# A change to a kernel

A Trainium2 kernel in raw Bass. Each change is traced through the code before it is run; then its result is given, and at the end why.

## The inputs

From the reference program:

~~~python
kernel_name = 'mk_gnn_ffn_d1_gnn_r8_8d9202'
~~~

The reference program's inputs, by name, type and shape:

~~~text
x: float32 [6250, 256]
src: int32 [206250]
dst: int32 [206250]
L0_gnn_W: float32 [256, 256]
L0_gnn_b: float32 [256]
L0_gnn_prelu_a: float32 [256]
L0_ffn_Wr: float32 [256, 8]
L0_ffn_br: float32 [8]
L0_ffn_W1: float32 [8, 256, 512]
L0_ffn_b1: float32 [8, 512]
L0_ffn_W2: float32 [8, 512, 256]
L0_ffn_b2: float32 [8, 256]
L0_ffn_gamma: float32 [256]
L0_ffn_beta: float32 [256]
~~~

## The kernel

This version passes the check below. Parts that the changes do not touch are left out, as marked.

~~~python
import itertools
from contextlib import ExitStack
import concourse.bass as bass
from concourse import mybir
ALU = mybir.AluOpType
ACT = mybir.ActivationFunctionType
AXX = mybir.AxisListType.X
F32 = mybir.dt.float32
F32R = mybir.dt.float32r
BF16 = mybir.dt.bfloat16
I32 = mybir.dt.int32
U32 = mybir.dt.uint32
ds = bass.ds
P = 128
LN_EPS = 1e-5
CAPACITY_FACTOR = 1.25
TOP_K = 2
# ... lines 18 to 24 left out
SG = GROUPS // STEPS
# ... lines 26 to 33 left out
def edge_columns(E):
    assert RANGE % (2 * SC) == 0
# ... lines 36 to 38 left out
def gnn_ffn_kernel(nc, a, out, E):
    x, src, dst, pairs = a["x"], a["src"], a["dst"], a["pairs"]
    N, D = out.shape
    NX, _, F = a["W1"].shape
    T = -(-N // P)
    REST = N - (T - 1) * P
    KD, KF = D // P, F // P
# ... lines 46 to 50 left out
    assert GROUPS == 1 << GROUP_BITS and NCUT * T <= 512
# ... lines 52 to 62 left out
    CAP = float(-(-N * CAPACITY_FACTOR // NX))
    GT = 3
    NG = (T - 1) // GT
# ... lines 66 to 70 left out
    assert COUNT_AT + GROUPS == T
    assert FIX_ENDS[-1] == HELD and FIX_ENDS[HELD - 1] < FIRST
    ROOT = float(D) ** 0.5
    WARM = (12, 12, 8)
    CF = TOP_K * KF
    assert T % 4 == 1 and T == NG * GT + 1 and NG % 2 == 0
    assert T * P << POS_BITS < 1 << 24 and COLS % SEGS == 0 and SEG <= 256 and SEGS * USED % SC == 0
    assert HSTEPS % 2 == 0 and STEPS % 2 == 0 and KEYS <= 512 and MID <= 256
    assert CUTS == (WINDOWS[0][0], WINDOWS[1][0], WINDOWS[0][1], WINDOWS[2][0], WINDOWS[1][1], WINDOWS[2][1]) and CUTS[0] == 0 and CUTS[-1] == GN
    x1_dram = nc.dram_tensor("x1_dram", (T * P, D), F32, kind="Internal").ap()
    h_table = nc.dram_tensor("h_table", (T * P, 2 * D), F32, kind="Internal").ap()
    with ExitStack() as ctx:
        def sb(name, shape, dt=F32):
            return ctx.enter_context(nc.sbuf_tensor(name, shape, dt))
        def sem(name):
            return ctx.enter_context(nc.semaphore(name))
        x_parts = [(0, 4), (4, 12), (12, 24), (24, 36), (36, T)]
        ident = sb("ident", [P, P])
# ... lines 89 to 95 left out
        dinv = sb("dinv", [P, T])
        eps = sb("eps", [P, 1])
        neg_half = sb("neg_half", [P, 1])
        bias_bc = sb("bias_bc", [P, D])
        slope_bc = sb("slope_bc", [P, D])
        gamma_bc = sb("gamma_bc", [P, D])
        beta_bc = sb("beta_bc", [P, D])
# ... lines 103 to 108 stand in the diff
        row_i = sb("row_i", [ROWS, 1], I32)
        row_g = sb("row_g", [ROWS, 1], I32)
        row_j = sb("row_j", [ROWS, 1], I32)
        row_key = sb("row_key", [ROWS, 1])
        row_is = sb("row_is", [ROWS, CPG])
        first_key = sb("first_key", [ROWS, T])
        unsorted = sb("unsorted", [P, 1])
# ... lines 116 to 155 left out
        route = sb("route", [1, 12, NX])
        route_ix = sb("route_ix", [1, 8], U32)
        zmean = sb("zmean", [P, KD])
        wts = sb("wts", [P, TOP_K])
        b1e = sb("b1e", [P, TOP_K, KF])
# ... lines 161 to 165 left out
        assert nc.sbuf_base <= TAB_AT, (nc.sbuf_base, TAB_AT)
        def tenants(at, end=REGION_END):
            place_at = [at]
            def take(name, shape, dt=F32):
# ... lines 170 to 174 left out
                assert place_at[0] <= end
# ... lines 176 to 228 left out
        x1f, zf, zb, x1b = (room(n, [P, 2, GT, D]) for n in ("x1f", "zf", "zb", "x1b"))
        pre = room("pre", [P, GT, D])
        res = room("res", [P, 2, D])
        b2e = room("b2e", [P, TOP_K, D])
        b2w = room("b2w", [P, D])
# ... lines 234 to 237 left out
        banks = [ctx.enter_context(nc.psum_tensor(f"bank{i}", [P, 512], F32)) for i in range(8)]
        h_ps, turn_ps, deg = banks[0:2], banks[2:4], banks[4]
        cum_ps, off_ps, flag_ps = banks[5], banks[6], banks[7]
        adj_ps, acc, zsum, rt_ps = banks[0:SG], banks[4:6], banks[6], banks[7]
# ... lines 242 to 251 left out
        weights_in = sem("weights_in")
# ... lines 253 to 319 left out
        dst_free = sem("dst_free")
        rows_in = [sem(f"rows_in{u}") for u in range(U)]
        loc_ready = sem("loc_ready")
        onehot_ready = sem("onehot_ready")
        slot_free = sem("slot_free")
        zsum_ready = sem("zsum_ready")
        rt = sem("rt")
# ... lines 327 to 333 stand in the diff
        x1_in = [sem(f"x1_in{k}") for k in range(2)]
        shift_ready = sem("shift_ready")
        z_made = sem("z_made")
        prep = sem("prep")
        z_turned = sem("z_turned")
        zh_kept = sem("zh_kept")
        zl_kept = sem("zl_kept")
        h1_made = sem("h1_made")
        g_made = sem("g_made")
        gl_made = sem("gl_made")
        y_made = sem("y_made")
        norm = sem("norm")
        pow_ready = sem("pow_ready")
        done = sem("done")
        res_stored = sem("res_stored")
# ... lines 349 to 359 stand in the diff
        def hold(eng, semaphore, value):
            eng.wait_ge(semaphore, value)
            eng.sem_inc(held, 1)
        def tile(buf, t):
            return buf[:, ds(t, 1), :].rearrange("p o d -> p (o d)")
        def high_part(t):
            return tab[:, t, 0:D]
# ... lines 367 to 370 left out
        def tab_made(eng):
            eng.wait_ge(lo_made, T - HELD)
            eng.wait_ge(lo_fixed, HELD)
        def is_dense(eng):
            eng.wait_ge(flag_ready, 1)
            return eng.value_load(flag[0:1, 0:1], min_val=0, max_val=EDGES + CPG * T * ROWS) == 0
        def by_runs(eng):
            eng.wait_ge(runs_flag_ready, 1)
            return eng.value_load(runs_flag[0:1, 0:1], min_val=0, max_val=EDGES + P * SEGS) == 0
        def block_edges(eng, d):
            return (eng.value_load(table[0:1, 0, ds(d, 1)], min_val=0, max_val=EDGES),
                    eng.value_load(table[0:1, 1, ds(d, 1)], min_val=1, max_val=MAXB),
# ... lines 383 to 396 stand in the diff
            sp.dma_start(dst_all[:, 0:COLS], dst[0:EDGES].rearrange("(p c) -> p c", p=P)).then_inc(edges_in, 16)
            with nc.allow_non_contiguous_dma(reason="the edge after each partition's last, once"):
                sp.dma_start(dst_all[:, COLS:COLS + 1], dst[COLS:COLS + EDGES].rearrange("(p c) -> p c", p=P)[:, 0:1]).then_inc(edges_in, 16)
            sp.dma_start(W[:, :, 1:D + 1], a["W"].rearrange("(k p) n -> p k n", p=P)).then_inc(w_in, 16)
# ... lines 401 to 406 stand in the diff
            with sp.If(is_dense(sp)):
                sp.wait_ge(acc_ready, T)
            with sp.Else():
                tab_made(sp)
                sp.dma_start(dst_gen[:, :], dst[0:EDGES].rearrange("(p c) -> p c", p=P)).then_inc(g_dst_in, 16)
                sp.dma_start(h_table.rearrange("(t p) d -> p t d", p=P), tab[:, :, :].bitcast(F32)).then_inc(h_stored, 16)
                sp.wait_ge(table_ready, 1)
                with sp.Fori(0, T) as d:
                    start, n, first = block_edges(sp, d)
                    with sp.Fori(0, n) as j:
                        b = first + j
                        at = nc.s_assert_within(start + j * BATCH, 0, EDGES, skip_runtime_bounds_check_because="a block's last batch starts before its last edge")
                        def edges(t, lo, hi):
                            return t[ds(at, BATCH)].rearrange("(p u) -> p u", u=U)[:, lo:hi]
                        for h, (lo, hi) in enumerate(PARTS):
                            sp.wait_ge(slot_free, b * U + hi)
                            sp.dma_start(src_ix[h][:, :], edges(src, lo, hi)).then_inc(src_in[h], 16)
# ... lines 424 to 430 stand in the diff
                sp.wait_ge(res_stored, t * 16 + 16)
                sp.sem_inc(res_free, 1)
            with sp.Fori(0, T // 2) as i:
                for k in range(2):
                    store(i * 2 + k, k, P)
            store(T - 1, 0, REST)
        @block.gpsimd
        def _(pool):
            g = nc.gpsimd
            pool.sem_inc(x1_out, 2)
            pool.sem_inc(prep, 2 * PREP)
            for buf, value in ((ident[:, :], 0.0), (eps[:, :], LN_EPS), (ones[:, :], 1.0), (W[:, :, 0:1], -1.0 / (D * ROOT))):
                g.memset(buf, value).then_inc(first_consts, 1)
            pool.wait_ge(first_consts, N_FIRST - 1)
            g.affine_select(out=ident[:, :], in_=ident[:, :], compare_op=ALU.not_equal, fill=1.0, base=0,
# ... lines 446 to 465 left out
            def load_tile(d, k):
                g.dma_start(xin[:, k, :], x[ds(d * P, P), :]).then_inc(tile_in[k], 16)
# ... lines 468 to 471 left out
            def add_bias(d):
                hold(pool, low_kept, d + 3)
                pool.wait_ge(epi, d * EPI + (EPI + 1))
                g.tensor_tensor(low_b[:, :], low[:, :], bias_bc[:, :], ALU.add).then_inc(low_biased, 1)
            def store_x1(d, k):
                hold(pool, epi, d * EPI + (2 * EPI + 4))
                g.dma_start(x1_dram[ds(d * P, P), :], x1[:, k, :]).then_inc(x1_stored[k], 16)
            def finish_x1(k, stored):
                hold(pool, x1_stored[k], stored)
                pool.sem_inc(x1_out, 1)
            def add_z(d, k, n):
                hold(pool, zsum_done, d + 2)
                pool.wait_ge(epi, d * EPI + 3 * EPI)
                g.tensor_tensor(zacc[0:n, :], zacc[0:n, :], zst[0:n, k, :], ALU.add).then_inc(zsum_done, 1)
            def load_x1():
                for k in range(2):
                    g.dma_start(x1f[:, k, :, :], x1_group(k, GT)).then_inc(x1_in[k], 16)
            with pool.If(is_dense(pool)):
                def load_edges(d, k):
                    hold(pool, raw_free, d + 1)
                    g.tensor_copy(edge_ix[k][:, :], starts[:, ds(d, 1)]).then_inc(edge_ix_ready, 1)
                    hold(pool, edge_ix_ready, d + 1)
# ... lines 494 to 498 left out
                def add_loop(d, k):
                    hold(pool, bank_kept, d * (STEPS * SG) + (STEPS * SG + SG))
                    own = adj[k][:, ds(d * P, P)]
                    g.tensor_tensor(own, own.bitcast(F32), ident[:, :], ALU.add).then_inc(loop_added, 1)
# ... lines 503 to 532 left out
                with pool.Fori(0, T // 2 - 2) as i:
# ... lines 534 to 539 left out
            with pool.Else():
# ... lines 541 to 545 left out
                def gathers(d, nodes):
                    load_tile(d, 0)
                    _, n, first = block_edges(pool, d)
                    with pool.Fori(0, n) as j:
                        b = first + j
                        for h, (lo, hi) in enumerate(PARTS):
                            pool.wait_ge(src_in[h], (b + 1) * 16)
                            for u in range(lo, hi):
                                hold(pool, slot_free, b * U + (u + 1))
# ... lines 555 to 562 left out
                with pool.Fori(0, T - 1) as d:
# ... lines 564 to 568 left out
            def bc(row, n):
                return row[:, :].rearrange("p (o d) -> p o d", o=1).to_broadcast([P, n, D])
            def prepare(gr, k, n, ahead):
                hold(pool, done, gr * (2 * GT) + 2 * GT)
                hold(pool, z_made, gr * GT + n)
                g.tensor_tensor(zb[:, k, 0:n, :], zf[:, k, 0:n, :], bc(b2w, n), ALU.add).then_inc(prep, 1)
                g.tensor_tensor(x1b[:, k, 0:n, :], x1f[:, k, 0:n, :], bc(beta_bc, n), ALU.add).then_inc(prep, 1)
                if ahead:
                    hold(pool, prep, gr * PREP + 3 * PREP)
                    g.dma_start(x1f[:, k, 0:ahead, :], x1_group(gr + 2, ahead)).then_inc(x1_in[k], 16)
# ... lines 579 to 588 stand in the diff
                    power(gr * GT + m)
                prepare(gr + 2, k, n, ahead)
            with pool.Fori(0, NG // 2 - 2) as i:
                for k in range(2):
                    powers_and_next(i * 2 + k, k, GT, GT)
            powers_and_next(NG - 4, 0, GT, 1)
            powers_and_next(NG - 3, 1, GT, 0)
            powers_and_next(NG - 2, 0, 1, 0)
            for t in range((NG - 1) * GT, T):
                power(t)
        @block.vector
        def _(dve):
# ... lines 601 to 611 left out
            dve.sem_inc(zl_kept, KD)
            dve.sem_inc(gl_made, 2)
            dve.sem_inc(norm, 2 * NORM)
            dve.sem_inc(done, 4 * GT)
            def x_stats(tiles):
                for t in tiles:
# ... lines 618 to 621 left out
            def x_variance(tiles):
                settled()
                for t in tiles:
# ... lines 625 to 629 left out
            step(v.scalar_tensor_tensor(out=mark[1][:, :], in0=dst_all[:, 0:COLS], scalar=float(1 << POS_BITS), in1=position[:, :],
                                        op0=ALU.mult, op1=ALU.add))
            dve.wait_ge(w_mean, 1)
            for k in range(KD):
                v.scalar_tensor_tensor(out=W[:, k, 1:D + 1], in0=cum_ps[:, 0:D], scalar=-1.0 / D, in1=W[:, k, 1:D + 1],
                                       op0=ALU.mult, op1=ALU.add).then_inc(w_centred, 1)
            dve.wait_ge(rise_made, 1)
            settled()
            step(v.scalar_tensor_tensor(out=mark[0][:, :], in0=rise[:, :], scalar=0.0, in1=mark[1][:, :], op0=ALU.is_gt, op1=ALU.mult))
# ... lines 639 to 645 left out
            v.tensor_scalar(over_run[:, :], runs[:, :, USED], 0.0, None, ALU.is_gt, ALU.add, accum_out=overfull[:, :]).then_inc(found, 1)
# ... lines 647 to 664 left out
            def one_hot(hot, numbers, values):
                n, c = hot.shape[1], hot.shape[2]
                return v.tensor_tensor(hot, numbers, values.rearrange("p (o c) -> p o c", o=1).to_broadcast([P, n, c]), ALU.is_equal)
            among = pro[0]
            with dve.If(by_runs(dve)):
                for c in range(RSTEPS):
# ... lines 671 to 679 left out
                    v.tensor_tensor(hot_run[k], hot_run[k], by_pair(2), ALU.mult).then_inc(ones_ready, 1)
                    if c:
                        x_stats(dve_tiles[c - 1:c])
            with dve.Else():
                pro[0] = among
                x_stats(dve_tiles[0:RSTEPS - 1])
                def degree_step(c, k):
                    dve.wait_ge(counted, c + 1)
                    one_hot(hot_src[:, k, :, :], iota_src[:, :, :], low7[:, ds(c * SC, SC)]).then_inc(ones_ready, 1)
                    one_hot(hot_blk[k], iota_src[:, 0:T, :], high[:, ds(c * SC, SC)]).then_inc(ones_ready, 1)
# ... lines 690 to 710 left out
            v.tensor_scalar(deg_loop[:, :], deg_sb[:, :], 1.0, None, ALU.add).then_inc(deg_kept, 1)
            def root_of(lo, hi):
                v.scalar_tensor_tensor(out=scale[:, lo:hi], in0=xmv[:, lo:hi, 1], scalar=LN_EPS, in1=deg_loop[:, lo:hi],
                                       op0=ALU.add, op1=ALU.mult).then_inc(root_in, 1)
# ... lines 715 to 721 left out
            v.tensor_scalar(first_key[:, :], block_key[:, :], row_key[:, :], None, ALU.add).then_inc(decoded, 1)
# ... lines 723 to 734 left out
            v.tensor_scalar(width[:, :, :], width[:, :, :], float(P), None, ALU.is_gt, ALU.add, accum_out=lost[:, :]).then_inc(lost_made, 1)
# ... lines 736 to 741 left out
            v.tensor_scalar(starts[:, :], pick[:, 0, :], 2.0, None, ALU.mult).then_inc(starts_ready, 1)
# ... lines 743 to 758 left out
            def low_of(t):
                dve.wait_ge(hi_made, t - HELD + 1)
                v.scalar_tensor_tensor(out=low_part(t), in0=h_ps[t % 2][:, 1:D + 1], scalar=scale[:, t:t + 1],
                                       in1=high_part(t).bitcast(F32), op0=ALU.mult, op1=ALU.subtract).then_inc(lo_made, 1)
            def fix_low(t):
                dve.wait_ge(hi_fixed, t + 1)
                v.scalar_tensor_tensor(out=low_part(t), in0=unscaled(t), scalar=scale[:, t:t + 1],
                                       in1=high_part(t).bitcast(F32), op0=ALU.mult, op1=ALU.subtract).then_inc(lo_fixed, 1)
            def last_tiles(between):
# ... lines 768 to 778 left out
                dve.wait_ge(weights_in, N_WEIGHTS)
            def x1_sum(d, k, alone):
# ... lines 781 to 784 left out
                v.scalar_tensor_tensor(out=agg[:, :], in0=acc[k][:, 0:D], scalar=dinv[:, ds(d, 1)], in1=low_b[:, :],
                                       op0=ALU.mult, op1=ALU.add).then_inc(epi, 1)
                x1_slope(e)
            def x1_slope(e):
                dve.wait_ge(epi, e + 1)
                v.scalar_tensor_tensor(out=neg[:, :], in0=agg[:, :], scalar=0.0, in1=slope_bc[:, :], op0=ALU.min, op1=ALU.mult).then_inc(epi, 1)
                dve.wait_ge(epi, e + 2)
                v.scalar_tensor_tensor(out=agg[:, :], in0=agg[:, :], scalar=0.0, in1=neg[:, :], op0=ALU.max, op1=ALU.add).then_inc(epi, 1)
            def x1_stats(d, k, alone, loaded):
# ... lines 794 to 797 left out
                v.tensor_tensor(x1[:, k, :], xin[:, k, :], agg[:, :], ALU.add).then_inc(epi, 1)
# ... lines 799 to 802 left out
            def x1_norm(d, k, alone):
                e = d * EPI + 2 * EPI
                hold(dve, sd2_made, d * 2 + 2)
                v.reciprocal(rstd[:, ds(d, 1)], sd[:, 0:1]).then_inc(epi, 1)
                dve.wait_ge(epi, e + 7)
                dve.wait_ge(zsum_done, d + (1 + alone))
                v.tensor_scalar(zst[:, k, :], x1[:, k, :], mvb[:, 0:1], rstd[:, ds(d, 1)], ALU.subtract, ALU.mult).then_inc(epi, 1)
            with dve.If(is_dense(dve)):
                def decode(b, k, loaded):
# ... lines 812 to 816 left out
                    v.scalar_tensor_tensor(out=place_row[:, :], in0=blk_i[:, :], scalar=float(-P), in1=source, op0=ALU.mult, op1=ALU.add).then_inc(decoded, 1)
                    v.scalar_tensor_tensor(out=wide[:, :], in0=target, scalar=float(T), in1=blk_i[:, :], op0=ALU.mult, op1=ALU.add).then_inc(decoded, 1)
                    dve.wait_ge(decoded, b * 4 + 4)
                    dve.sem_inc(raw_free, 1)
                    v.tensor_scalar(key_row[:, :], wide[:, :], first_key[:, ds(b, 1)], float(MID), ALU.add, ALU.min).then_inc(decoded, 1)
# ... lines 822 to 857 left out
                between = {}
# ... lines 859 to 879 left out
                v.scalar_tensor_tensor(out=neg[:, :], in0=acc[0][:, D:2 * D], scalar=dinv[:, T - 1:T], in1=bias_bc[:, :],
                                       op0=ALU.mult, op1=ALU.add).then_inc(last_low, 1)
                dve.wait_ge(last_low, 1)
                v.scalar_tensor_tensor(out=agg[:, :], in0=acc[0][:, 0:D], scalar=dinv[:, T - 1:T], in1=neg[:, :],
                                       op0=ALU.mult, op1=ALU.add).then_inc(epi, 1)
# ... lines 885 to 890 left out
                v.tensor_scalar(zst[:, 0, :], x1[:, 0, :], mvb[:, 0:1], rstd[:, T - 1:T], ALU.subtract, ALU.mult).then_inc(epi, 1)
                dve.wait_ge(sd2_made, (T - 1) * 2 + 2)
            with dve.Else():
# ... lines 894 to 896 left out
                v.tensor_copy(ident_r[:, :], ident[:, :]).then_inc(consts, 1)
# ... lines 898 to 929 left out
                gstep(v.scalar_tensor_tensor(out=span[:, 0:1], in0=span[:, 0:1], scalar=BIG, in1=span[:, 1:2], op0=ALU.add, op1=ALU.min))
# ... lines 931 to 933 left out
                gstep(v.tensor_scalar(over[:, :], batch_starts[:, :], span[:, 2:3], None, ALU.is_lt, ALU.add, accum_out=span[:, 3:4]))
                gsettled()
                gstep(v.tensor_scalar(span[:, 3:4], span[:, 3:4], 1.0, None, ALU.max))
                assert gs[0] == G_SPAN
# ... lines 938 to 942 left out
                with dve.Fori(0, T) as d:
                    _, n, first = block_edges(dve, d)
                    with dve.Fori(0, n) as j:
# ... lines 946 to 948 left out
                        v.tensor_scalar(dst_loc[:, :], dst_ix[:, :], block_node[:, ds(d, 1)], None, ALU.subtract).then_inc(loc_ready, 1)
# ... lines 950 to 958 left out
            v.scalar_tensor_tensor(out=shift[:, :], in0=mean[:, :], scalar=-1.0, in1=rstd[:, :], op0=ALU.mult, op1=ALU.mult).then_inc(shift_ready, 1)
            rs = [0]
            def rstep(ins):
                rs[0] += 1
                ins.then_inc(rt, 1)
            def rsettled():
                dve.wait_ge(rt, rs[0])
            def row(i, n=NX):
# ... lines 967 to 970 left out
            rstep(v.tensor_scalar(zmean[:, :], zsum[:, 0:KD], 1.0 / N, None, ALU.mult))
            dve.wait_ge(rt_pe, 1)
            rstep(v.scalar_tensor_tensor(out=row(0), in0=rt_ps[0:1, 0:NX], scalar=-1.0, in1=br[:, :], op0=ALU.mult, op1=ALU.subtract))
            rsettled()
            rstep(v.tensor_reduce(cell(0), row(0), AXX, ALU.min))
            assert rs[0] == ROUTE_EXP[0]
            dve.wait_ge(rt_act, 1)
            rstep(v.reciprocal(cell(2), cell(1)))
            rsettled()
            rstep(v.tensor_scalar(row(2), row(10), cell(2), float(N), ALU.mult, ALU.mult))
            rstep(v.tensor_scalar(row(1), row(10), cell(2), None, ALU.mult))
            rsettled()
            rstep(v.reciprocal(row(3), row(2)))
            rsettled()
            rstep(v.tensor_scalar(row(4), row(3), CAP, 1.0, ALU.mult, ALU.min))
            rsettled()
            rstep(v.scalar_tensor_tensor(out=row(5), in0=row(1), scalar=-1.0, in1=row(4), op0=ALU.mult, op1=ALU.mult))
            rsettled()
            rstep(v.tensor_reduce(cell(3), row(5), AXX, ALU.min))
            assert rs[0] == ROUTE_EXP[1]
            dve.wait_ge(rt_act, 2)
            rstep(v.max(row(7), row(6)))
            rsettled()
            rstep(v.max_index(route_ix[:, :], row(7), row(6)))
            assert rs[0] == ROUTE_IX
            rstep(v.reciprocal(cell(5), cell(4)))
            rsettled()
            rstep(v.tensor_scalar(row(9, TOP_K), row(7, TOP_K), cell(5), -1.0, ALU.mult, ALU.mult))
            assert rs[0] == ROUTE_EXP[2]
            dve.wait_ge(rt_act, 3)
            rstep(v.reciprocal(cell(7), cell(6)))
            rsettled()
            rstep(v.tensor_scalar(row(11, TOP_K), row(10, TOP_K), cell(7), None, ALU.mult))
            assert rs[0] == ROUTE_W
# ... lines 1005 to 1016 stand in the diff
                t = g * GT + m
                e = t * NORM + 2 * NORM
                dve.wait_ge(y_made, t + (2 * GT + 1))
                dve.wait_ge(prep, g * PREP + (2 * PREP + 1))
                dve.wait_ge(done, t * 2 + (2 * GT + 2))
                v.tensor_tensor(pre[:, m, :], y_ps[(k * GT + m) % 2][:, 0:D], zb[:, k, m, :], ALU.add).then_inc(norm, 1)
                hold(dve, norm, e + 1)
                v.bn_stats(stf[:, m, :], pre[:, m, :]).then_inc(norm, 1)
                hold(dve, norm, e + 2)
                v.bn_aggr(mvf[:, m, :], stf[:, m, :]).then_inc(norm, 1)
                dve.wait_ge(norm, e + 3)
                v.tensor_scalar(vare[:, ds(t, 1)], mvf[:, m, 1:2], LN_EPS, None, ALU.add).then_inc(norm, 1)
            def out_end(g, k, m):
                t = g * GT + m
                v.scalar_tensor_tensor(out=pre[:, m, :], in0=pre[:, m, :], scalar=mvf[:, m, 0:1], in1=gamma_bc[:, :],
                                       op0=ALU.subtract, op1=ALU.mult).then_inc(done, 1)
                dve.wait_ge(pow_ready, t + 1)
                dve.wait_ge(done, t * 2 + (4 * GT + 1))
                dve.wait_ge(prep, g * PREP + (2 * PREP + 2))
                dve.wait_ge(res_free, t + 1)
                v.scalar_tensor_tensor(out=res[:, (k * GT + m) % 2, :], in0=pre[:, m, :], scalar=rstdf[:, ds(t, 1)], in1=x1b[:, k, m, :],
                                       op0=ALU.mult, op1=ALU.add).then_inc(done, 1)
            def output(g, k, n):
                out_stats(g, k, 0)
                for m in range(1, n):
                    out_stats(g, k, m)
# ... lines 1043 to 1062 stand in the diff
                    split_g(i * 2 + (k + 1), 1 - k, GT * P)
                    split_z(i * 2 + (k + 2), k, GT * P)
                    output(i * 2 + k, k, GT)
            split_g(NG - 1, 1, GT * P)
            split_z(NG, 0, P)
            output(NG - 2, 0, GT)
            split_g(NG, 0, P)
            output(NG - 1, 1, GT)
            output(NG, 0, 1)
        @block.scalar
        def _(act):
# ... lines 1074 to 1076 left out
            act.sem_inc(zh_kept, KD)
# ... lines 1078 to 1101 left out
            def tile_step(t, then=None):
# ... lines 1103 to 1119 left out
                if t == KEY_AT:
                    act.wait_ge(iota_made, 3)
                    s.copy(iota_key[:, :, :], iota_wide[:, :].rearrange("p (n o) -> p n o", o=1).to_broadcast([P, KEYS, PAIR])).then_inc(key_made, 1)
# ... lines 1123 to 1126 left out
            def last_tiles(between):
                for t in range(SPLIT, T):
                    tile_step(t, between.get(t))
            def keep_low(d, k):
                act.wait_ge(acc_ready, d + 1)
                act.wait_ge(low_biased, d + 1)
                s.activation(low[:, :], acc[k][:, D:2 * D], ACT.Copy, scale=dinv[:, ds(d, 1)]).then_inc(low_kept, 1)
            def deviation(d):
                act.wait_ge(epi, d * EPI + (2 * EPI + 6))
                s.copy(mean[:, ds(d, 1)], mvb[:, 0:1]).then_inc(sd2_made, 1)
                s.activation(sd[:, 0:1], mvb[:, 1:2], ACT.Sqrt, bias=eps[:, :]).then_inc(sd2_made, 1)
            with act.If(is_dense(act)):
# ... lines 1139 to 1166 left out
                with act.Fori(0, (T - 5) // 2) as i:
# ... lines 1168 to 1177 left out
            with act.Else():
                last_tiles({})
                with act.Fori(0, T) as d:
                    keep_low(d, 0)
                    deviation(d)
            def exponents(i, out, in_, n, least, total_at):
                act.wait_ge(rt, ROUTE_EXP[i])
                s.activation(route[0:1, out, 0:n], route[0:1, in_, 0:n], ACT.Exp, bias=least, scale=-1.0,
                             accum_out=route[0:1, 8, total_at:total_at + 1]).then_inc(rt_act, 1)
            def normalise_again(g, k, n, loaded, first=0):
                act.wait_ge(x1_in[k], loaded)
                act.wait_ge(z_turned, g + 1)
                act.wait_ge(prep, g * PREP + PREP)
                for m in range(first, n):
                    t = g * GT + m
                    s.activation(zf[:, k, m, :], x1f[:, k, m, :], ACT.Identity, scale=rstd[:, ds(t, 1)], bias=shift[:, ds(t, 1)]).then_inc(z_made, 1)
            def keep_z(g, k, n):
                act.wait_ge(z_turned, g + 3)
                for q in range(KD):
                    s.copy(zTh[:, k, q, 0:n], zt_ps[q][:, 0:n]).then_inc(zh_kept, 1)
            def gelus(g, k, n, tiles):
                for c in tiles:
                    if c == 0:
                        act.wait_ge(y_made, g * GT + GT)
                    act.wait_ge(h1_made, g * CF + (c + 1))
                    bias = b1e[:, c // KF, c % KF:c % KF + 1]
                    s.activation(gh[:, k, c, 0:n], h1_ps[c % 4][:, 0:n], ACT.Gelu, bias=bias).then_inc(g_made, 1)
                    act.wait_ge(gl_made, g * CF + (c + 1))
                    s.activation(gf[:, c % 2, 0:n], h1_ps[c % 4][:, 0:n], ACT.Gelu, bias=bias).then_inc(g_made, 1)
            exponents(0, 10, 0, NX, route[0:1, 8, 0:1], 1)
            act.wait_ge(shift_ready, 1)
            normalise_again(0, 0, GT - 1, 16)
            exponents(1, 6, 5, NX, route[0:1, 8, 3:4], 4)
            normalise_again(0, 0, GT, 16, GT - 1)
            exponents(2, 10, 9, TOP_K, route[0:1, 9, 0:1], 6)
            s.activation(sd1[:, 0:1], eps[:, :], ACT.Gelu)
            keep_z(0, 0, GT * P)
            normalise_again(1, 1, GT, 16)
# ... lines 1216 to 1228 stand in the diff
                for k in range(2):
                    gelus(i * 2 + (k + 1), 1 - k, GT * P, range(half))
                    normalise_again(i * 2 + (k + 2), k, GT, i * 16 + 32)
                    gelus(i * 2 + (k + 1), 1 - k, GT * P, range(half, CF))
                    keep_z(i * 2 + (k + 2), k, GT * P)
            gelus(NG - 1, 1, GT * P, range(half))
            normalise_again(NG, 0, 1, (NG // 2 + 1) * 16)
            gelus(NG - 1, 1, GT * P, range(half, CF))
            keep_z(NG, 0, P)
            gelus(NG, 0, P, range(CF))
        @block.tensor
        def _(pe):
            mm = nc.tensor.matmul
# ... lines 1242 to 1249 left out
            for q in range(KD):
                last = mm(cum_ps[:, 0:D], ones[:, :], W[:, q, 1:D + 1], start=(q == 0), stop=(q == KD - 1))
            last.then_inc(w_mean, 1)
            def turn_x(t):
# ... lines 1254 to 1258 left out
                for q in range(KD):
                    last = nc.tensor.transpose(turn_ps[t % 2][:, q * P:(q + 1) * P], xs[:, t, q * P:(q + 1) * P], ident[:, :])
                last.then_inc(x_turned, 1)
            def make_h(t):
# ... lines 1263 to 1267 left out
                for q in range(KD):
                    last = mm(h_ps[t % 2][:, 0:D + 1], xT[t % 4][:, q * P:(q + 1) * P], W[:, q, :], start=(q == 0), stop=(q == KD - 1))
                last.then_inc(h_made, 1)
            def tiles(lo, hi):
# ... lines 1272 to 1277 left out
            pe.wait_ge(w_centred, KD)
            tiles(0, 5)
            pe.wait_ge(unsorted_ready, 1)
            pe.wait_ge(found, 1)
            mm(flag_ps[0:1, 8:9], unsorted[:, :], ones[:, 0:1], start=True, stop=False)
            mm(flag_ps[0:1, 8:9], overfull[:, :], ones[:, 0:1], start=False, stop=True).then_inc(runs_checked, 1)
            tiles(5, 7)
            with pe.If(by_runs(pe)):
                for c in range(RSTEPS):
                    k = c % 2
                    pe.wait_ge(ones_ready, c * 2 + 2)
                    for q in range(SC):
                        last = mm(deg[:, 0:T], hot_src[:, k, :, q], hot_run[k][:, q // PAIR, :, q % PAIR],
                                  start=(c == 0 and q == 0), stop=True, skip_group_check=True)
                    last.then_inc(counted, 1)
                    if c < RSTEPS - 1:
                        tiles(7 + c, 8 + c)
                pe.wait_ge(counted, RSTEPS + 2)
            with pe.Else():
                pe.wait_ge(consts, N_CONSTS)
                mm(deg[:, 0:T], zero[:, :], zero[:, 0:T], start=True, stop=True)
                def count(c, k):
                    pe.wait_ge(ones_ready, c * 2 + 2)
                    for q in range(SC):
                        last = mm(deg[:, 0:T], hot_src[:, k, :, q], hot_blk[k][:, :, q], start=False, stop=True, skip_group_check=True)
                    last.then_inc(counted, 1)
                with pe.Fori(0, HSTEPS // 2) as i:
# ... lines 1305 to 1307 left out
                tiles(7, 6 + RSTEPS)
# ... lines 1309 to 1312 left out
            mm(cum_ps[0:T, 0:ROWS], deg_sb[:, :], ones[:, 0:ROWS], start=True, stop=True).then_inc(cum_made, 1)
            tiles(at, at + 1)
            pe.wait_ge(total_kept, 1)
            mm(off_ps[0:ROWS, 0:NCUT * T], total[:, :], before[:, :, :].rearrange("p i t -> p (i t)"), start=True, stop=True)
            for i in range(NCUT):
                last = mm(off_ps[0:ROWS, i * T:(i + 1) * T], below[:, i, :], deg_sb[:, :], start=False, stop=True, skip_group_check=True)
            last.then_inc(off_made, 1)
            tiles(at + 1, at + 4)
            pe.wait_ge(lost_made, 1)
            mm(flag_ps[0:1, 0:1], unsorted[:, :], ones[:, 0:1], start=True, stop=False)
# ... lines 1323 to 1328 stand in the diff
            pe.wait_ge(flag_ready, 1)
            with pe.If(is_dense(pe)):
                def turn_edges(b, first=False):
                    pe.wait_ge(decoded, b * 4 + 5)
                    if not first:
                        pe.wait_ge(turned_kept, b)
                    for i, row in enumerate((place_row, key_row)):
                        last = mm(edge_ps[:, i * ROWS:(i + 1) * ROWS], row[:, :], order[:, :], start=True, stop=True)
                    last.then_inc(edges_turned, 1)
                def count_edges(b, s):
                    kk = s % 2
                    pe.wait_ge(hot_ready, b * ((1 + CPG) * STEPS) + (1 + CPG) * (s + 1))
                    for g in range(SG):
                        pe.wait_ge(bank_kept, b * (STEPS * SG) + (s * SG + g + 1))
                        for j, (lo, hi) in enumerate(WIN):
                            last = mm(adj_ps[g][:, lo:hi], hot_src[:, kk, :, j * SG + g], hot_win[kk][j][:, g // PAIR, :, g % PAIR],
                                      start=(j == 0), stop=True, skip_group_check=True)
                        last.then_inc(bank_ready, 1)
                def count_first(i):
# ... lines 1348 to 1351 left out
                    for j, (lo, hi) in enumerate(WIN):
                        last = mm(first_ps[i % 3][:, lo:hi], hot_src[:, s % 2, :, j * SG + g], hot_win[s % 2][j][:, g // PAIR, :, g % PAIR],
                                  start=(j == 0), stop=True, skip_group_check=True)
                    last.then_inc(bank_ready, 1)
                def add_rows(k, lo, hi):
                    for q in range(lo, hi):
                        last = mm(acc[k][:, :], adj[k][:, q * P:(q + 1) * P], tab[:, q, :], start=(q == 0), stop=(q == T - 1), skip_group_check=True)
# ... lines 1359 to 1377 left out
                for t in range(SPLIT, T):
                    tiles(t, t + 1)
# ... lines 1380 to 1385 left out
                with pe.Fori(0, T // 2 - 1) as i:
# ... lines 1387 to 1389 left out
                window(T - 1, 0, False, False)
                stay_warm(WARM[0])
                pe.wait_ge(zsum_done, T + 1)
                mm(zsum[:, 0:KD], zero[:, :], zero[:, 0:KD], start=True, stop=True, skip_group_check=True)
                for q in range(KD):
                    mm(zsum[:, q:q + 1], zacc[:, q * P:(q + 1) * P], ones[:, 0:1], start=False, stop=True, skip_group_check=True)
                pe.wait_ge(epi, (T + 2) * EPI)
# ... lines 1397 to 1402 stand in the diff
                pe.wait_ge(consts, N_CONSTS + 1)
                pe.wait_ge(g_pro, G_LIM)
                for k in range(2):
                    last = nc.tensor.transpose(lim_ps[k][0:T, 0:P], lim[:, k, :], ident[:, :])
                last.then_inc(lim_turned, 1)
                pe.wait_ge(g_pro, G_SPAN)
                for k, (col, mat) in enumerate(((0, ident[0:T, 0:T]), (3, ident[0:T, 0:T]), (3, before[:, 0, :]))):
                    last = mm(table_ps[k], span[:, col:col + 1], mat, start=True, stop=True)
                last.then_inc(table_made, 1)
                pe.wait_ge(table_ready, 1)
                with pe.Fori(0, T) as d:
# ... lines 1414 to 1416 left out
                    mm(acc[0][:, :], ident_r[:, :], tile(tab, d), start=True, stop=True)
                    with pe.Fori(0, n) as j:
                        b = first + j
                        for u in range(U):
                            pe.wait_ge(onehot_ready, b * U + (u + 1 + U))
                            pe.wait_ge(rows_in[u], (b + 1) * 16)
                            mm(acc[0][:, :], onehot[:, u, :], rows[:, u, :], start=False, stop=True, skip_group_check=True).then_inc(slot_free, 1)
                    pe.wait_ge(slot_free, (first + n + 1) * U)
                    pe.sem_inc(acc_ready, 1)
                pe.wait_ge(zsum_done, T + 2)
# ... lines 1427 to 1436 stand in the diff
                pe.wait_ge(zl_kept, g * KD + KD)
                for m in range(n):
                    for q in range(KD):
                        last = nc.tensor.transpose(zt_ps[q][:, m * P:(m + 1) * P], zf[:, k, m, q * P:(q + 1) * P], ident[:, :])
                last.then_inc(z_turned, 1)
            def hidden(g, k, n):
                pe.wait_ge(zl_kept, g * KD + 2 * KD)
                for e in range(TOP_K):
                    pe.wait_ge(w_split, e + 1)
                    for f in range(KF):
                        c = e * KF + f
                        pe.wait_ge(g_made, g * (2 * CF) + (2 * c + 2))
                        terms = [(W1h, z, q) for q in range(KD) for z in (zTh, zTl)] + [(W1l, zTh, q) for q in range(KD)]
                        for i, (w, z, q) in enumerate(terms):
                            if f == 0 and i == 2 * KD:
                                pe.wait_ge(rt, ROUTE_WTS + 1 + e)
# ... lines 1453 to 1476 stand in the diff
                    output(i * 2 + k, k, GT)
            hidden(NG - 1, 1, GT * P)
            turn_z(NG, 0, 1)
            output(NG - 2, 0, GT)
            hidden(NG, 0, P)
            output(NG - 1, 1, GT)
            output(NG, 0, 1)
INPUTS = {"x": "x", "src": "src", "dst": "dst", "L0_gnn_W": "W", "L0_gnn_b": "b", "L0_gnn_prelu_a": "prelu_a",
          "L0_ffn_Wr": "Wr", "L0_ffn_br": "br", "L0_ffn_W1": "W1", "L0_ffn_b1": "b1", "L0_ffn_W2": "W2",
          "L0_ffn_b2": "b2", "L0_ffn_gamma": "gamma", "L0_ffn_beta": "beta"}
# ... lines 1487 to 1512 left out
~~~

## The check

Each version is built for the chip and then run in the instruction-level simulator with its race detector on. The run must end, and the outputs must be finite and agree with the reference within bounds. A version can fail by a data race, a semaphore race, a deadlock, NaN or inf, wrong values, a read of memory that it has not written, or a refusal by the build. The simulator fills memory that was never written with NaN and refuses most reads of bytes that still belong to an earlier tile.

## Change 1, to the kernel above

~~~diff
--- before.py
+++ after.py
@@ -103,6 +103,7 @@
         W = sb("W", [P, KD, D + 1])
         Wr = sb("Wr", [P, KD, NX])
         br = sb("br", [1, NX])
+        b1_rows = sb("b1_rows", [NX * KF, P])
         below = sb("below", [P, NCUT, ROWS])
         before = sb("before", [T, NCUT, T])
         block_key = sb("block_key", [ROWS, T])
@@ -327,7 +328,10 @@
         rt_pe = sem("rt_pe")
         rt_act = sem("rt_act")
         w1_in = [sem(f"w1_in{k}") for k in range(TOP_K)]
-        b1_in = [sem(f"b1_in{k}") for k in range(TOP_K)]
+        b1_turned = sem("b1_turned")
+        b1_ready = sem("b1_ready")
+        b2_in = [sem(f"b2_in{k}") for k in range(TOP_K)]
+        x1b_first = sem("x1b_first")
         w2_in = [sem(f"w2_in{k}") for k in range(TOP_K)]
         last_low = sem("last_low")
         w_split = sem("w_split")
@@ -349,11 +353,11 @@
         res_free = sem("res_free")
         N_FIRST = 5
         N_CONSTS = 10 + NCUT
-        N_WEIGHTS = 16 * 6
+        N_WEIGHTS = 16 * 7
         EPI = 8
         NORM = 4
         PREP = 2
-        ROUTE_IX, ROUTE_W, ROUTE_WTS, ROUTE_W1, ROUTE_END = 12, 16, 17, 19, 23
+        ROUTE_IX, ROUTE_W, ROUTE_WTS, ROUTE_W1, ROUTE_B2, ROUTE_END = 12, 16, 17, 19, 21, 23
         ROUTE_EXP = (3, 10, 14)
         G_LIM, G_SPAN = 9, 15
         block = ctx.enter_context(nc.Block())
@@ -383,14 +387,14 @@
                     eng.value_load(table[0:1, 2, ds(d, 1)], min_val=0, max_val=MAXB * T))
         def x1_group(g, n):
             return x1_dram[ds(g * (GT * P), n * P), :].rearrange("(t p) d -> p t d", p=P)
-        def load_expert(eng, k):
+        def load_W1(eng, k):
             eng.wait_ge(rt, ROUTE_IX)
             e = eng.value_load(route_ix[0:1, k:k + 1], min_val=0, max_val=NX - 1)
             eng.dma_start(W1e[:, k, :, :], a["W1"][ds(e, 1), :, :].rearrange("e (k p) f -> p (e k) f", p=P)).then_inc(w1_in[k], 16)
-            with nc.allow_non_contiguous_dma(reason="512 biases, once"):
-                eng.dma_start(b1e[:, k, :], a["b1"][ds(e, 1), :].rearrange("e (k p) -> p (e k)", p=P)).then_inc(b1_in[k], 16)
+            return e
+        def load_W2(eng, k, e):
+            eng.dma_start(b2e[:, k, :], a["b2"][ds(e, 1), :].to_broadcast([P, D])).then_inc(b2_in[k], 16)
             eng.dma_start(W2e[:, k, :, :], a["W2"][ds(e, 1), :, :].rearrange("e (k p) d -> p (e k) d", p=P)).then_inc(w2_in[k], 16)
-            eng.dma_start(b2e[:, k, :], a["b2"][ds(e, 1), :].to_broadcast([P, D])).then_inc(w2_in[k], 16)
         @block.sync
         def _(sp):
             sp.sem_inc(res_free, 2)
@@ -401,6 +405,7 @@
             for i, (lo, hi) in enumerate(x_parts):
                 sp.dma_start(xs[:, lo:hi, :], x[lo * P:hi * P, :].rearrange("(t p) d -> p t d", p=P)).then_inc(x_in[i], 16)
             sp.dma_start(Wr[:, :, :], a["Wr"].rearrange("(k p) n -> p k n", p=P)).then_inc(weights_in, 16)
+            sp.dma_start(b1_rows[:, :], a["b1"].rearrange("e (k p) -> (e k) p", p=P)).then_inc(weights_in, 16)
             sp.dma_start(br[:, :], a["br"].rearrange("(o n) -> o n", o=1)).then_inc(weights_in, 16)
             for buf, name in ((bias_bc, "b"), (slope_bc, "prelu_a"), (gamma_bc, "gamma"), (beta_bc, "beta")):
                 sp.dma_start(buf[:, :], a[name].rearrange("(o n) -> o n", o=1).to_broadcast([P, D])).then_inc(weights_in, 16)
@@ -424,7 +429,9 @@
                             if h == 0:
                                 sp.wait_ge(dst_free, b + 1)
                                 sp.dma_start(dst_ix[:, :], edges(dst, 0, U)).then_inc(dst_in, 16)
-            load_expert(sp, 0)
+            e = load_W1(sp, 0)
+            sp.wait_ge(w1_in[1], 16)
+            load_W2(sp, 0, e)
             def store(t, kk, n):
                 sp.wait_ge(done, t * 2 + (2 * GT * 2 + 2))
                 sp.dma_start(out[ds(t * P, n), :], res[0:n, kk, :]).then_inc(res_stored, 16)
@@ -579,10 +586,15 @@
             def power(t):
                 hold(pool, norm, t * NORM + 3 * NORM)
                 g.tensor_tensor(rstdf[:, ds(t, 1)], vare[:, ds(t, 1)], neg_half[:, :], ALU.pow).then_inc(pow_ready, 1)
-            load_expert(pool, 1)
+            e = load_W1(pool, 1)
             pool.wait_ge(x1_out, T + 2)
-            pool.wait_ge(rt, ROUTE_END)
-            prepare(0, 0, GT, GT)
+            pool.wait_ge(x1b_first, 1)
+            hold(pool, z_made, GT)
+            g.dma_start(x1f[:, 0, :, :], x1_group(2, GT)).then_inc(x1_in[0], 16)
+            load_W2(pool, 1, e)
+            pool.wait_ge(rt, ROUTE_B2)
+            g.tensor_tensor(zb[:, 0, :, :], zf[:, 0, :, :], bc(b2w, GT), ALU.add).then_inc(prep, PREP)
+            hold(pool, gl_made, 2 + 2 * CF)
             prepare(1, 1, GT, GT)
             def powers_and_next(gr, k, n, ahead):
                 for m in range(GT):
@@ -1005,12 +1017,16 @@
             dve.wait_ge(rt_pe, 2)
             rstep(v.tensor_copy(wts[:, :], rt_ps[:, 64:64 + TOP_K]))
             rsettled()
+            dve.wait_ge(b1_turned, 1)
+            for k in range(TOP_K):
+                e = dve.value_load(route_ix[0:1, k:k + 1], min_val=0, max_val=NX - 1)
+                v.tensor_copy(b1e[:, k, :], zsum[:, ds(e * KF + P, KF)]).then_inc(b1_ready, 1)
             def split_z(g, k, n):
                 for q in range(KD):
                     dve.wait_ge(zh_kept, g * KD + (KD + q + 1))
                     v.tensor_tensor(zTl[:, k, q, 0:n], zt_ps[q][:, 0:n], zTh[:, k, q, 0:n].bitcast(F32), ALU.subtract).then_inc(zl_kept, 1)
-            def split_g(g, k, n):
-                for c in range(CF):
+            def split_g(g, k, n, tiles=range(CF)):
+                for c in tiles:
                     dve.wait_ge(g_made, g * (2 * CF) + (2 * c + 10))
                     v.tensor_tensor(gl[:, k, c, 0:n], gf[:, c % 2, 0:n], gh[:, k, c, 0:n].bitcast(F32), ALU.subtract).then_inc(gl_made, 1)
             def out_stats(g, k, m):
@@ -1043,20 +1059,28 @@
                     out_end(g, k, m - 1)
                 out_end(g, k, n - 1)
             split_z(0, 0, GT * P)
+            dve.wait_ge(x1_in[0], 16)
+            beta_b = beta_bc[:, :].rearrange("p (o d) -> p o d", o=1).to_broadcast([P, GT, D])
+            v.tensor_tensor(x1b[:, 0, :, :], x1f[:, 0, :, :], beta_b, ALU.add).then_inc(x1b_first, 1)
             for k in range(TOP_K):
                 dve.wait_ge(w_split, k + 1)
                 rstep(v.tensor_tensor(W1l[:, k, :, :], W1e[:, k, :, :], W1h[:, k, :, :].bitcast(F32), ALU.subtract))
             assert rs[0] == ROUTE_W1 and TOP_K == 2
+            split_g(0, 0, GT * P, range(2))
             split_z(1, 1, GT * P)
-            split_g(0, 0, GT * P)
+            for k in range(TOP_K):
+                dve.wait_ge(b2_in[k], 16)
+            rstep(v.tensor_scalar(b2w[:, :], b2e[:, 0, :], wts[:, 0:1], None, ALU.mult))
+            rsettled()
+            rstep(v.scalar_tensor_tensor(out=b2w[:, :], in0=b2e[:, 1, :], scalar=wts[:, 1:2], in1=b2w[:, :],
+                                         op0=ALU.mult, op1=ALU.add))
+            assert rs[0] == ROUTE_B2
+            split_g(0, 0, GT * P, range(2, CF))
             for k in range(TOP_K):
                 dve.wait_ge(w_split, TOP_K + k + 1)
                 rstep(v.scalar_tensor_tensor(out=W2l[:, k, :, :], in0=W2e[:, k, :, :], scalar=wts[:, k:k + 1],
                                              in1=W2h[:, k, :, :].bitcast(F32), op0=ALU.mult, op1=ALU.subtract))
-            rstep(v.tensor_scalar(b2w[:, :], b2e[:, 0, :], wts[:, 0:1], None, ALU.mult))
-            rsettled()
-            rstep(v.scalar_tensor_tensor(out=b2w[:, :], in0=b2e[:, 1, :], scalar=wts[:, 1:2], in1=b2w[:, :],
-                                         op0=ALU.mult, op1=ALU.add))
+            dve.wait_ge(x1b_first, 1)
             assert rs[0] == ROUTE_END
             with dve.Fori(0, NG // 2 - 1) as i:
                 for k in range(2):
@@ -1216,13 +1240,13 @@
             for k in range(TOP_K):
                 act.wait_ge(w1_in[k], 16)
                 s.copy(W1h[:, k, :, :], W1e[:, k, :, :]).then_inc(w_split, 1)
+            act.wait_ge(b1_ready, TOP_K)
+            gelus(0, 0, GT * P, range(2))
             keep_z(1, 1, GT * P)
-            for k in range(TOP_K):
-                act.wait_ge(b1_in[k], 16)
-            gelus(0, 0, GT * P, range(CF))
+            gelus(0, 0, GT * P, range(2, CF))
             act.wait_ge(rt, ROUTE_WTS)
             for k in range(TOP_K):
-                act.wait_ge(w2_in[k], 2 * 16)
+                act.wait_ge(w2_in[k], 16)
                 s.activation(W2h[:, k, :, :], W2e[:, k, :, :], ACT.Copy, scale=wts[:, k:k + 1]).then_inc(w_split, 1)
             half = CF // 2
             with act.Fori(0, NG // 2 - 1) as i:
@@ -1323,6 +1347,11 @@
             mm(flag_ps[0:1, 0:1], lost[:, :], ones[0:ROWS, 0:1], start=False, stop=True).then_inc(flag_made, 1)
             tiles(at + 4, SPLIT)
             pe.wait_ge(weights_in, N_WEIGHTS)
+            def logits():
+                pe.wait_ge(rt, 1)
+                for q in range(KD):
+                    last = mm(rt_ps[0:1, 0:NX], zmean[:, q:q + 1], Wr[:, q, :], start=(q == 0), stop=(q == KD - 1))
+                last.then_inc(rt_pe, 1)
             def stay_warm(n):
                 for _ in range(n):
                     mm(banks[2][:, :], hot_src[:, 0, :, 0], hot_key[:, 0, 0:512], start=True, stop=True)
@@ -1397,6 +1426,8 @@
                 for q in range(KD):
                     last = mm(zsum[:, q:q + 1], zst[0:REST, 0, q * P:(q + 1) * P], ones[0:REST, 0:1], start=False, stop=True, skip_group_check=True)
                 last.then_inc(zsum_ready, 1)
+                logits()
+                stay_warm(WARM[1])
             with pe.Else():
                 tiles(SPLIT, T)
                 tab_made(pe)
@@ -1427,10 +1458,7 @@
                 for q in range(KD):
                     last = mm(zsum[:, q:q + 1], zacc[:, q * P:(q + 1) * P], ones[:, 0:1], start=True, stop=True)
                 last.then_inc(zsum_ready, 1)
-            pe.wait_ge(rt, 1)
-            for q in range(KD):
-                last = mm(rt_ps[0:1, 0:NX], zmean[:, q:q + 1], Wr[:, q, :], start=(q == 0), stop=(q == KD - 1))
-            last.then_inc(rt_pe, 1)
+                logits()
             def turn_z(g, k, n):
                 pe.wait_ge(z_made, g * GT + n)
                 pe.wait_ge(zh_kept, g * KD + KD)
@@ -1453,24 +1481,31 @@
                             last = mm(h1_ps[c % 4][:, 0:n], w[:, e, q, f * P:(f + 1) * P], z[:, k, q, 0:n],
                                       start=(i == 0), stop=(i == len(terms) - 1))
                         last.then_inc(h1_made, 1)
-            def output(g, k, n):
+            def output(g, k, n, between=None):
                 pe.wait_ge(rt, ROUTE_END)
                 pe.wait_ge(gl_made, g * CF + (CF + 2))
                 for m in range(n):
+                    if m == 1 and between:
+                        between()
                     pe.wait_ge(norm, (g * GT + m) * NORM + 1)
                     terms = [(x_, w, c) for c in range(CF) for x_, w in ((gh, W2h), (gh, W2l), (gl, W2h))]
                     for i, (x_, w, c) in enumerate(terms):
                         last = mm(y_ps[(k * GT + m) % 2][:, 0:D], x_[:, k, c, m * P:(m + 1) * P], w[:, c // KF, c % KF, :],
                                   start=(i == 0), stop=(i == len(terms) - 1))
                     last.then_inc(y_made, 1)
-            stay_warm(WARM[1])
+            nc.tensor.transpose(zsum[:, P:P + NX * KF], b1_rows[:, :], ident[0:NX * KF, 0:NX * KF]).then_inc(b1_turned, 1)
             turn_z(0, 0, GT)
             pe.wait_ge(rt, ROUTE_W)
             mm(rt_ps[:, 64:64 + TOP_K], ones[0:1, :], route[0:1, 11, 0:TOP_K], start=True, stop=True).then_inc(rt_pe, 1)
             turn_z(1, 1, GT)
             stay_warm(WARM[2])
             hidden(0, 0, GT * P)
-            with pe.Fori(0, NG // 2 - 1) as i:
+            hidden(1, 1, GT * P)
+            output(0, 0, GT, lambda: turn_z(2, 0, GT))
+            hidden(2, 0, GT * P)
+            turn_z(3, 1, GT)
+            output(1, 1, GT)
+            with pe.Fori(1, NG // 2 - 1) as i:
                 for k in range(2):
                     hidden(i * 2 + (k + 1), 1 - k, GT * P)
                     turn_z(i * 2 + (k + 2), k, GT)
~~~

### Trace

1. The diff, in order.
   - `b1_rows` [NX*KF, P] is a new SBUF tensor.
   - `b1_in` goes. `b1_turned`, `b1_ready`, `b2_in[2]` and `x1b_first` arrive.
   - `N_WEIGHTS` becomes 112, and `ROUTE_B2 = 21` is added.
   - `load_expert` splits into `load_W1` and `load_W2`, and SP loads all b1 rows once.
   - SP waits for `w1_in[1]` before `load_W2`.
   - Pool replaces `prepare(0, ...)` with a reload of `x1f[0]`, `load_W2`, a `zb[0]` add and a hold on `gl_made`.
   - DVE copies biases from `zsum` into `b1e`, makes `x1b[0]`, splits `split_g(0)` in two, and makes `b2w` before W2l.
   - ACT runs two gelus before `keep_z(1)`.
   - PE moves the logits into both branches and transposes `b1_rows` into `zsum`. It also peels the first loop trip, with `turn_z(2)` inside `output(0)`.

2. Weight loads. Wr, b1_rows, br and four broadcasts make seven DMAs, so 7*16 = 112 = `N_WEIGHTS`. PE waits for it before the branch, so b1_rows has landed before the transpose. The source merges (e k) with steps F and P, and F = KF*P, so rows are contiguous.

3. Transpose of biases. Input is [NX*KF, P], identity is [NX*KF, NX*KF], and output is `zsum[:, P:P+NX*KF]`, fp32, inside one 512-column bank. Column P + e*KF + k holds b1[e, k*P+p], and DVE reads `ds(e * KF + P, KF)`: the right expert and order. Could it hit DVE's read of `zsum[:, 0:KD]` for `zmean`? `logits()` waits for rt 1, which is that read's completion, and the transpose follows on PE in either branch.

4. Does DVE read `route_ix` too early? `rsettled()` stands before the value_load, and the write was counted at ROUTE_IX = 12. Its PSUM read waits on `b1_turned`. ACT waits `b1_ready` 2 before the first real `b1e` use. A later PE tenant of bank 6 is named on left-out lines. If it is `y_ps`, `output(0)` waits rt 23, long after the copies. If it were `zt_ps`, turn_z(0) would follow the transpose at once. `rt_ps` and the warm-up bank also limit the map, but the printed lines do not settle it.

5. rt counts. ROUTE_W 16, wts 17, W1l 18 and 19, b2w 20 and 21, W2l 22 and 23. The asserts for W1, B2 and END hold. `hidden` waits 18 + e, reached by W1l. `b2w` is read by Pool after rt 21, and the in-place second step follows `rsettled()`.

6. b2e and W2e. DVE waits both `b2_in`, one 16 each. ACT waits `w2_in[k]` 16, now one DMA each. SP waits `w1_in[1]`, signalled by Pool's own load, which has no dependence on SP there. Pool's `load_W2` waits `x1b_first`, which DVE signals before it waits for `b2_in`. No cycle.

7. x1f[0] reload. Readers of group 0 are ACT's normalise (z_made 3, held) and DVE's beta add (`x1b_first`). Both are waited for before the DMA. DVE's wait for `x1_in[0]` 16 precedes `x1b_first`, so the second DMA's increments cannot satisfy it. ACT later waits 32.

8. prep. It starts at 4, and the `zb[0]` add with `then_inc(prep, PREP)` gives 6. out_stats(0) waits 5 and out_end waits 6. `normalise_again(2)` waits 6, so zf[0] is not overwritten before that add reads it. `x1b[0]` no longer counts in prep, but DVE waits `x1b_first` itself. prepare(1) brings 8, matching its inner hold 4*PREP = 8. prepare(2) waits done 18 before it rewrites x1b[0], after all of output(0). An engine increment of 2 is new among the printed compute lines. The overview of the Trainium skill gives compute semaphores an increment of 1; whether a larger immediate is refused it does not say, while its DMA page lets larger values be added for DMAs. A small risk remains.

9. Does `hold(pool, gl_made, 2 + 2 * CF)` hang? gl_made starts at 2, and split_g(0) and split_g(1) reach exactly 2+2CF. DVE runs split_g(1) before output(0), hence before it needs pow_ready. ACT's gelus(1) needs normalise_again(2) midway, which needs prep 6 and x1_in[0] 32, both issued before this hold. It closes.

10. First gelus. hidden(0) c=0..3 use the initial g_made 8, and c=4 needs 10, from gelu 0. Gelus 0 and 1 need gl_made 1 and 2, initially 2. ACT then waits z_turned 4 for keep_z(1), and turn_z(1) precedes hidden(0) on PE. DVE splits tiles 0 and 1 (g_made 10 and 12), then split_z(1), then the rest. ACT gelu 2 needs gl_made 3, supplied. The orders match on both engines.

11. PE peel. hidden(1) waits zl_kept 3*KD, after split_z(1). Its later tiles need gelus(1), whose c=0 wait is y_made 6, the implied initial value. output(0) m=0 needs rt 23, gl_made CF+2 and norm 1. Then turn_z(2) waits z_made 9, zh_kept 3*KD and zl_kept 3*KD. All come from ACT and DVE work that precedes their need of turn_z(2). keep_z(2) waits z_turned 5, then split_z(2), and DVE's out_stats(0) waits y_made 7. PE m=2 waits norm 9, given by out_stats(0). hidden(2), turn_z(3) and output(1) are the old second half. The loop from 1 takes middle trip i=2: hidden 5, turn_z 6, output 4, as before, and the ending is unchanged.

12. Overwrites of zTh[0]: keep_z(2) follows turn_z(2), which follows hidden(0) on PE. The PSUM page says matmuls complete in program order, so the buffer is free.

13. x1b is written earlier than before. Older tenants' users on PE end before turn_z(0), on which DVE's split_z(0) depends through ACT. Only `stay_warm(WARM[2])` still reads `hot_src` and `hot_key`. Their addresses against x1b are on left-out lines, so this is not settled.

14. Space. b1_rows adds 512 bytes per partition against `nc.sbuf_base <= TAB_AT`, whose total cannot be formed. Growth is small.

15. Weighing. No printed line gives a certain fault: counts, waits and order agree. What remains possible is the tenancy under stay_warm, the bank map and the increment of 2. The riskiest new access is the bank-6 bias read, begun by `b1_turned` and expected to be closed by the rt 23 wait. A pass is forecast.

Verdict before the run: it passes the check (chance of passing: 75 in 100).

### Result

The version passed the check. It also gave the right result on a Trainium2 chip.

## Why change 1 passed

A near version failed with a data race:

~~~text
PsumBankConflict: PSUM bank conflict (core 0): PE WRITE(bank7) and the earlier DVE READ(bank7) both use PSUM bank 7, partitions 0-31, and nothing orders them: the earlier instruction is DVE instruction #1557 and engine PE is only synchronized with DVE instructions through #1556.
Prior Instruction I-2445 : DVE TensorScalarPtr wait:S[rt_pe]>=1 out=[dt.float32@route_set:[[96, 1], [1, 8]]] in=[dt.float32@bank7_set:[[512, 1], [1, 8]], -1, dt.float32@br_set:[[8, 1], [1, 8]]] op0=AluOpType.mult reverse0=False op1=AluOpType.subtract reverse1=False apply_transpose=False is_tensor_scalar_addr=False is_scalar_tensor_tensor=True is_tensor_tensor_scan=False negate_second_output=False  update:S[rt]++1
[cut]
~~~

From that version to this one:

~~~diff
--- before.py
+++ after.py
@@ -1021,5 +1021,5 @@
             for k in range(TOP_K):
                 e = dve.value_load(route_ix[0:1, k:k + 1], min_val=0, max_val=NX - 1)
-                v.tensor_copy(b1e[:, k, :], rt_ps[:, ds(e * KF + P, KF)]).then_inc(b1_ready, 1)
+                v.tensor_copy(b1e[:, k, :], zsum[:, ds(e * KF + P, KF)]).then_inc(b1_ready, 1)
             def split_z(g, k, n):
                 for q in range(KD):
@@ -1494,5 +1494,5 @@
                                   start=(i == 0), stop=(i == len(terms) - 1))
                     last.then_inc(y_made, 1)
-            nc.tensor.transpose(rt_ps[:, P:P + NX * KF], b1_rows[:, :], ident[0:NX * KF, 0:NX * KF]).then_inc(b1_turned, 1)
+            nc.tensor.transpose(zsum[:, P:P + NX * KF], b1_rows[:, :], ident[0:NX * KF, 0:NX * KF]).then_inc(b1_turned, 1)
             turn_z(0, 0, GT)
             pe.wait_ge(rt, ROUTE_W)
~~~

The new bias transpose is the easiest place to break. It is a PE write placed right after `logits()` and, in the dense branch, `stay_warm(WARM[1])`, while DVE is still working through the routing.

It writes `zsum[:, P:P + NX * KF]`, bank 6. The earlier DVE read of that bank makes `zmean` from `zsum[:, 0:KD]`. That read is the first rt step, and `pe.wait_ge(rt, 1)` inside `logits()` waits for it. Both branches call `logits()`.

The near version wrote the same transpose to `rt_ps`, bank 7. DVE reads `rt_ps[0:1, 0:NX]` into `row(0)` after `rt_pe` reaches 1, and PE next waits on rt only at `ROUTE_W`, after the transpose. The message names that read: rt_pe>=1, `bank7_set` and `br_set` as inputs, DVE #1557. PE was synchronized only through #1556, likely the `zmean` step. Columns 0 to 7 and columns from 128 up are disjoint, but the message counts the bank and partitions 0-31. The Trainium skill's PSUM page likewise guards by bank and quadrant, not by address.

The `wts` matmul also writes bank 7, but `pe.wait_ge(rt, ROUTE_W)` stands before it. DVE's later bias read waits for `b1_turned`.

The trace in hindsight. The forecast was right. Step 3 decided it: it matched the transpose into `zsum` with the `zmean` read and closed it with the rt 1 wait in both branches. Step 15 named the later bias read as the riskiest access, while the near run points to the transpose's write that step 3 had already closed. Steps 4, 13 and 14 rested on left-out lines: the later tenant of bank 6, the addresses of `hot_src` against `x1b`, and the space total. Some of the starting values used in steps 10 and 11, such as g_made 8 and y_made 6, were inferred from waits. The pass shows that the build takes the compute increment of 2 and the space, and that the checker found no conflict over the tenants; the chip gave the right result in its own run.

To carry over. When a PE write is added to a PSUM bank with unused columns, list the other engines' earlier accesses to that bank and quadrant and find the PE wait that covers each, since disjoint columns do not separate them.
